# A change to a kernel

A Trainium2 kernel in raw Bass. Each change is traced through the code before it is run; then its result is given, and at the end why.

## The inputs

From the reference program:

~~~python
kernel_name = 'mk_gnn_preln_d1_gnn_r16_8da1f6'
~~~

The reference program's inputs, by name, type and shape:

~~~text
x: float32 [6250, 64]
src: int32 [206250]
dst: int32 [206250]
edge_attr_64: float32 [206250, 64]
L0_gnn_enc_node_w: float32 [64, 64]
L0_gnn_enc_node_b: float32 [64]
L0_gnn_enc_edge_w: float32 [64, 64]
L0_gnn_enc_edge_b: float32 [64]
L0_gnn_ln_g: float32 [4, 64]
L0_gnn_ln_b: float32 [4, 64]
L0_gnn_mlp1_w: float32 [4, 64, 128]
L0_gnn_mlp1_b: float32 [4, 128]
L0_gnn_mlp_ln_g: float32 [4, 128]
L0_gnn_mlp_ln_b: float32 [4, 128]
L0_gnn_mlp2_w: float32 [4, 128, 64]
L0_gnn_mlp2_b: float32 [4, 64]
L0_gnn_t: float32 [4]
~~~

## The kernel

This version passes the check below. Parts that the changes do not touch are left out, as marked.

~~~python
import concourse.bass as bass
from concourse import mybir
from contextlib import ExitStack
N_NODES = 6250
N_EDGES = 206250
C = 64
BANK = 512
C2 = 2 * C
LAYERS = 4
P = 128
STREAMS = 4
LANES = 32
N = 256
W = 2 * N
BLOCKS = N // LANES
CHUNKS = 202
PAIRS = CHUNKS // 2
N2 = 2 * N
# ... lines 19 to 22 left out
QUARTER = CHUNKS * N
EDGE_ROWS = STREAMS * QUARTER
COLS = EDGE_ROWS // P
assert COLS * P == EDGE_ROWS and EDGE_ROWS >= N_EDGES
RUN = N2 + 1
TRACK = 4 * RUN
# ... lines 29 to 31 left out
TILES = -(-N_NODES // P)
GROUP = 7
GROUPS = TILES // GROUP
# ... lines 35 to 37 left out
FIRST = tuple(sum(WIDTHS[:i]) for i in range(NODE_GROUPS))
assert sum(WIDTHS) == TILES and max(WIDTHS) <= GROUP
FIND = 512
FIND_BLOCKS = EDGE_ROWS // FIND
SEEK = TILES + 2
assert FIND_BLOCKS * FIND == EDGE_ROWS
PIECES = 6
TARGETS = 3
EMPTY_ROW = EDGE_ROWS
MERGED_ROW = EDGE_ROWS + 1
STATE_ROWS = MERGED_ROW + TARGETS
HEADS = 2 * LANES
TRACK_PARTS = 16
TRACK_ROWS = HEADS // TRACK_PARTS
EPS_MSG = 1e-7
EPS_LN = 1e-5
BIG = 1e38
def build_program(nc, x, src, dst, dst_blocks, few, ids, attr, enc_w, edge_w, w1, w2, rows, columns, final_row, consts, out):
# ... lines 56 to 59 left out
    ds = bass.ds
# ... lines 61 to 70 left out
    with ctx:
        def sb(name, shape, dt=f32):
            return ctx.enter_context(nc.sbuf_tensor(name, shape, dt))
        def sem(name):
            return ctx.enter_context(nc.semaphore(name))
        cst = sb("cst", [P, 3 * P + TILES + 12])
        ident, down, wrap = (cst[:, P * i:P * i + P] for i in range(3))
        node_ids = cst[:, 3 * P:3 * P + TILES]
        seek_off, head_sign, head_off, head_row_base = (
            cst[:, 3 * P + TILES + 2 * i:3 * P + TILES + 2 * i + 2] for i in range(4))
        head_base = cst[:, 3 * P + TILES + 8:3 * P + TILES + 12]
        encw_s = sb("encw_s", [C + 1, C])
        edgew_s = sb("edgew_s", [P, 4 * P])
        columns_s = sb("columns_s", [P, 6 * LAYERS])
        w1_s = sb("w1_s", [C + 1, C2])
# ... lines 86 to 88 left out
        final_s = sb("final_s", [P, C])
        t_col = sb("t_col", [P, 1])
        bias_col = sb("bias_col", [P, 2])
        mix = sb("mix", [C + 1, C + 1])
# ... lines 93 to 98 left out
        eps_ln = sb("eps_ln", [P, 1])
        dst_i = sb("dst_i", [P, COLS + 1], i32)
        resets_s = sb("resets_s", [P, COLS], bf16)
        few_i = sb("few_i", [P, FIND_BLOCKS - 1 + PIECES], i32)
# ... lines 103 to 105 left out
        ids_i = sb("ids_i", [P, 3], i32)
        ids_f = sb("ids_f", [P, 3])
        seek = sb("seek", [P, SEEK])
        found = sb("found", [P, 2, SEEK])
        block_i = sb("block_i", [P, SEEK], i32)
        find_tmp = sb("find_tmp", [P, 10, SEEK])
        place = sb("place", [P, 4, SEEK], i32)
        end_i = sb("end_i", [P, TILES], i32)
        head_tmp = sb("head_tmp", [P, 5, 2])
        head_at = sb("head_at", [P, 4])
        head_place = sb("head_place", [P, 5, 2], i32)
        head_i = sb("head_i", [P, 4], i32)
        head_row_i = sb("head_row_i", [P, 2], i32)
# ... lines 119 to 127 left out
        track = [sb(f"track{u}", [P, TRACK]) for u in range(2)]
# ... lines 129 to 131 left out
        run = [sb(f"run{s}", [P, 2 * W]) for s in range(2)]
# ... lines 133 to 135 left out
        found_rows = [arena[:, 2048 + FIND * i:2048 + FIND * i + FIND].bitcast(i32) for i in range(GROUP)]
        x_s = sb("x_s", [P, TILES * C])
        h = sb("h", [P, TILES * C])
        tab = sb("tab", [P, TILES * C])
        pre = [sb(f"pre{s}", [P, GROUP * C]) for s in range(2)]
        preT = sb("preT", [C + 1, GROUP * P])
# ... lines 142 to 152 stand in the diff
        stats2 = sb("stats2", [P, GROUP * 6])
        moments2 = sb("moments2", [P, GROUP * 2])
# ... lines 155 to 164 left out
        empty = sb("empty", [1, C2])
        psum = ctx.enter_context(nc.psum_tensor("psum", [P, 8 * BANK], f32))
# ... lines 167 to 171 left out
        tails_ps = psum[0:TARGETS, 4 * BANK:4 * BANK + 6 * P]
        heads_ps = psum[0:TARGETS, 4 * BANK + 6 * P:4 * BANK + 6 * P + 2 * HEADS]
        preT_ps = psum[:, 0:GROUP * P]
        hid_ps = psum[:, 2 * BANK:2 * BANK + GROUP * C2]
        normT_ps = psum[:, 4 * BANK:4 * BANK + GROUP * P]
        conv_ps = psum[:, 6 * BANK:6 * BANK + GROUP * C]
# ... lines 178 to 183 stand in the diff
        dst_in = sem("dst_in")
        seek_in = sem("seek_in")
# ... lines 186 to 191 left out
        set_up = sem("set_up")
        made = sem("made")
        columns_ready = sem("columns_ready")
        prepare_steps = sem("prepare_steps")
        mix_ready = sem("mix_ready")
        mixed = sem("mixed")
# ... lines 198 to 215 left out
        rows_stored = [sem(f"rows_stored{s}") for s in range(2)]
        track_stored = [sem(f"track_stored{s}") for s in range(2)]
# ... lines 218 to 224 stand in the diff
        head_ready = sem("head_ready")
        carry_ready = sem("carry_ready")
# ... lines 227 to 259 left out
        enc = {k: sem("enc_" + k) for k in ("stats", "var", "dev", "rstd", "shift", "pre", "T", "Tcopy", "mm", "z")}
        pe_passed = sem("pe_passed")
        pool_passed = sem("pool_passed")
# ... lines 263 to 266 left out
        def wait(eng, s, count):
            if not (isinstance(count, int) and count <= 0):
                eng.wait_ge(s, count)
        def hold(eng, passed, s, count):
            if not (isinstance(count, int) and count <= 0):
                eng.wait_ge(s, count)
                eng.sem_inc(passed, 1)
        def chunk_quads(eng, layer, body, tail=2):
# ... lines 275 to 289 left out
        def variances(pairs):
            return pairs[:, :].rearrange("p (t m) -> p t m", m=2)[:, :, 1]
        def means(pairs):
            return pairs[:, :].rearrange("p (t m) -> p t m", m=2)[:, :, 0]
        def halves(columns):
            return columns.rearrange("p (q w) -> p q w", q=2)
        def pairs_before(layer, j, u):
            return SLOT_PAIRS[u] * layer + j
        def table_stores(layer):
            return 16 * (GROUPS + NODE_GROUPS * layer)
        def all_layers(eng, body):
# ... lines 301 to 306 stand in the diff
        def _(sp):
            def load_params(layer):
                sp.dma_start(w1_s[:, :], w1[layer]).then_inc(params_in, 16)
                sp.dma_start(w2_s[:, :], w2[layer]).then_inc(params_in, 16)
                sp.dma_start(rows_s[:, :], rows[layer]).then_inc(params_in, 16)
            def load_attr(m, u):
                wait(sp, product_done, 2 * m - 2)
                sp.dma_start(attr_s[u][:, :], attr[m]).then_inc(attr_in[u], 16)
            def load_resets(m, u):
                sp.dma_start(made_resets[u],
                             resets_v[m].unsqueeze(1).to_broadcast([STREAMS, LANES, N2])).then_inc(reset_in[u], 16)
            def store_products(m, j, u):
                sp.wait_ge(product_copied, 2 * m + 2)
                sp.wait_ge(reset_in[u], 16 * (j + 1))
# ... lines 321 to 339 stand in the diff
            sp.dma_start(state[EMPTY_ROW:EMPTY_ROW + 1, :], empty[:, :]).then_inc(empty_out, 16)
            sp.wait_ge(resets_made, 1)
# ... lines 342 to 351 left out
            with sp.Fori(0, GROUPS) as g:
                sp.wait_ge(enc["z"], g + 1)
                sp.dma_start(table_v[:, ds(g * GROUP, GROUP), :],
                             tab[:, ds(g * GROUP * C, GROUP * C)].rearrange("p (t c) -> p t c", c=C)).then_inc(table_out, 16)
            store_products(2, 1, 0)
            load_attr(4, 0)
            def layer_body(layer):
                def store_rows(n, m, u):
                    sp.wait_ge(rows_ready, n + 2)
                    sp.dma_start(state_v[m], rows_out[u][:, :]).then_inc(rows_stored[u], 16)
                def pair(n, m, j, u):
                    known = isinstance(j, int)
                    after = u if known and m + 2 >= PAIRS else m + 2
                    if isinstance(layer, int):
                        if not known or m + 2 < PAIRS:
                            sp.wait_ge(product_out[u], 16 * (j + 2))
                        if not known or m + LEAD + 1 < PAIRS:
                            load_resets(m + LEAD + 1, u)
                        if not known or m + LEAD < PAIRS:
                            store_products(m + LEAD, j + 1 + u, 1 - u)
                        if not known or m + LEAD + 2 < PAIRS:
                            load_attr(m + LEAD + 2, 1 - u)
                    final = isinstance(m, int) and m == PAIRS - 1
                    if not (isinstance(m, int) and m == 0):
                        store_rows(n - 2, m - 1, 1 - u)
                    sp.wait_ge(scanned, n + 2)
                    if not final:
                        load_edges(after, u)
                    sp.dma_start(tracks_v[m], track[u][LANES:LANES + HEADS, :]).then_inc(track_stored[u], 16)
                    if final:
                        store_rows(n, m, u)
                        load_edges(after, u)
                pair_quads(sp, layer, pair, tail=LEAD + 2 if isinstance(layer, int) else 3)
                sp.wait_ge(merged_ready, layer + 1)
                sp.dma_start(state[MERGED_ROW:MERGED_ROW + TARGETS, :], merged[:, :]).then_inc(merged_stored, 16)
                for i in range(NODE_GROUPS):
                    sp.wait_ge(tab_ready, layer * NODE_GROUPS + i + 1)
                    sp.dma_start(table_v[:, FIRST[i]:FIRST[i] + WIDTHS[i], :],
                                 tab[:, tiles(i, C)].rearrange("p (t c) -> p t c", c=C)).then_inc(table_out, 16)
# ... lines 391 to 400 left out
            sp.dma_start(out, arena[:, 0:TILES * C]).then_inc(out_stored, 16)
# ... lines 402 to 408 left out
            sp.wait_ge(resets_out, 16)
        @block.gpsimd
# ... lines 411 to 417 stand in the diff
            def layer_body(layer):
                hold(pool, pool_passed, table_out, table_stores(layer))
                def chunk(n, k, j, i, last):
                    u, st = i // 2, i % 2
                    if st == 0:
                        hold(pool, pool_passed, idx_ready, PAIRS * layer + (2 if isinstance(k, int) and k == 0 else 2 * j + u + 1))
                    for b in range(BLOCKS):
                        at = W * st + C * b
# ... lines 426 to 432 left out
                if isinstance(layer, int):
                    pool.wait_ge(head_ready, 1)
# ... lines 435 to 440 left out
                for i in range(2):
                    pool.indirect_dma_start(
                        head_rows[:, C2 * i:C2 * i + C2], None, state[0:EDGE_ROWS, :],
                        bass.IndirectOffsetOnAxis(ap=head_row_i[0:TARGETS, i:i + 1], axis=0)).then_inc(heads_in, 16)
                hold(pool, pool_passed, empty_out, 16)
                if isinstance(layer, int):
                    pool.wait_ge(end_ready, 1)
                hold(pool, pool_passed, merged_stored, 16 * (layer + 1))
                for i in range(NODE_GROUPS):
                    for tile in range(FIRST[i], FIRST[i] + WIDTHS[i]):
                        pool.indirect_dma_start(
                            ends[:, tile, :], None, state,
                            bass.IndirectOffsetOnAxis(ap=end_i[:, tile:tile + 1], axis=0)).then_inc(ends_part[i], 16)
            all_layers(pool, layer_body)
        @block.tensor
        def _(pe):
            def products(n, j, u, st):
                if st == 0:
                    pe.wait_ge(attr_in[u], 16 * (j + 1))
                wait(pe, product_copied, n)
                for q in range(2):
                    for half in range(2):
                        at, col = N2 * half + N * st, P * (2 * q + half)
# ... lines 464 to 496 stand in the diff
                    with pe.Fori(2, QUADS) as j:
                        for i in range(4):
# ... lines 499 to 504 stand in the diff
                    pe.matmul(tails_ps[:, P * i:P * i + P], tails[:, i:i + 1].to_broadcast([P, TARGETS]), ident,
                              start=True, stop=True)
                hold(pe, pe_passed, head_done, layer + 1)
                for q in range(2):
                    last = pe.matmul(heads_ps[:, HEADS * q:HEADS * q + HEADS],
                                     head_m[:, q:q + 1].to_broadcast([HEADS, TARGETS]), ident[0:HEADS, 0:HEADS],
# ... lines 511 to 519 left out
                def hidden(i):
                    n = layer * NODE_GROUPS + i
                    pe.wait_ge(preT_copied, n + 1)
                    wait(pe, norm_ready, n)
# ... lines 524 to 534 left out
                def conv(i):
                    n = layer * NODE_GROUPS + i
                    pe.wait_ge(normT_ready, n + 1)
                    wait(pe, h_added, n)
# ... lines 539 to 551 left out
            all_layers(pe, layer_body)
        @block.scalar
# ... lines 554 to 589 stand in the diff
                copy_products(0, n % 2)
            def layer_body(layer):
                def copy_idx(m, u):
                    act.activation(idx_s[u][:, :], idx_all[:, ds(m * 2 * BLOCKS, 2 * BLOCKS)], ACT.Copy).then_inc(idx_ready, 1)
                def messages(n, j, i):
                    s, u, st = i % 2, i // 2, i % 2
                    act.wait_ge(summed, n + 1)
                    if st == 0:
                        wait(act, track_stored[u], 16 * pairs_before(layer, j, u))
                    for q in range(2):
                        at = RUN * q + N * st
                        last = act.activation(message[u][:, at:at + N], turned[s][:, N * q:N * q + N], ACT.Relu,
                                              bias=bias_col[:, q:q + 1])
                    last.then_inc(message_done, 1)
                def logits(n, i):
                    s, u, st = i % 2, i // 2, i % 2
                    act.wait_ge(message_done, n + 1)
                    act.activation(halves(logit[s]), halves(message[u])[:, :, N * st:N * st + N], ACT.Copy,
                                   scale=t_col[:, :]).then_inc(logit_done, 1)
# ... lines 609 to 672 left out
                def relu_norm(i):
# ... lines 674 to 676 left out
                    act.activation(normT[:, 0:WIDTHS[i] * P], normT_ps[:, 0:WIDTHS[i] * P], ACT.Relu,
                                   bias=w2_s[:, C + 1:C + 2], scale=w2_s[:, C:C + 1]).then_inc(normT_ready, 1)
                def spread_h(i):
                    n = layer * NODE_GROUPS + i
                    act.wait_ge(var2_ready, n + 1)
                    act.activation(dev2[:, 0:WIDTHS[i]], variances(moments2)[:, 0:WIDTHS[i]], ACT.Sqrt,
                                   bias=eps_ln[:, :]).then_inc(dev2_ready, 1)
# ... lines 684 to 694 left out
            all_layers(act, layer_body)
        @block.vector
# ... lines 697 to 712 stand in the diff
            v.tensor_scalar(piece_bias[:, :], piece_dst, ids_f[:, 2:3], None, ALU.is_equal).then_inc(seek_steps, 1)
            v.tensor_tensor(head_tmp[:, 0, :], piece_dst[:, 4:6], piece_dst[:, 1:3], ALU.not_equal).then_inc(seek_steps, 1)
            v.wait_ge(seek_steps, 4)
            v.tensor_tensor(piece_bias[:, 4:6], piece_bias[:, 4:6], head_tmp[:, 0, :], ALU.mult).then_inc(seek_steps, 1)
# ... lines 717 to 722 stand in the diff
                    v.wait_ge(seek_steps, 6 + max(t - 1, 0))
                    v.tensor_scalar((norm, square_junk)[t % 2][:, 0:FIND_BLOCKS - 1], lasts, seek[:, t:t + 1], 0.0, ALU.is_le, ALU.add,
                                    accum_out=found[:, 0, t:t + 1]).then_inc(seek_steps, 1)
                v.wait_ge(seek_steps, 6 + group[-1] + 1)
# ... lines 727 to 740 stand in the diff
                v.tensor_tensor(apart, arena[:, 1:COLS + 1], arena[:, 0:COLS], ALU.not_equal).then_inc(set_up, 1)
# ... lines 742 to 862 stand in the diff
                steps = 2 * layer
                v.tensor_scalar(t_col[:, :], columns_s[:, ds(layer * 6 + 4, 1)], 1.0, None, ALU.mult)
                v.tensor_tensor(bias_col[:, :], columns_s[:, ds(layer * 6, 2)], columns_s[:, ds(layer * 6 + 2, 2)],
                                ALU.add).then_inc(columns_ready, 1)
                hold(v, dve_passed, columns_ready, layer + 1)
                v.tensor_scalar(mix[0:C, C:C + 1], columns_s[0:C, ds(layer * 6 + 5, 1)], EPS_MSG, None, ALU.add).then_inc(mix_ready, 1)
# ... lines 869 to 871 left out
                v.tensor_scalar(mean_junk[:, C:C2], b2_row, -1.0 / C, 0.0, ALU.mult, ALU.add,
                                accum_out=neg_means[:, 1:2]).then_inc(prepare_steps, 1)
# ... lines 874 to 876 left out
                hold(v, dve_passed, mixed, layer + 1)
                v.tensor_scalar(mean_junk[0:C + 1, :], small_ps[0:C + 1, 0:C2], -1.0 / C2, 0.0, ALU.mult, ALU.add,
                                accum_out=neg_means[0:C + 1, 2:3]).then_inc(prepare_steps, 1)
# ... lines 880 to 885 stand in the diff
                    v.transpose(turned[s].rearrange("p (q b e) -> p b q e", q=2, e=LANES),
# ... lines 887 to 893 left out
                def run_maxima(n, j, i):
# ... lines 895 to 900 left out
                    for q in range(2):
                        at = RUN * q + N * st + 1
# ... lines 903 to 969 left out
                def leave(k):
# ... lines 971 to 976 stand in the diff
                k = CLOSE - 1
# ... lines 978 to 1112 left out
    at = [QUARTER * i for i in range(STREAMS)]
    pieces = dst[[at[1] - 1, at[1], at[3] - 1, at[3], at[2] - 1, at[2]]]
    few = np.concatenate([dst[FIND - 1:-FIND:FIND], pieces])[None]
    ids = np.zeros((P, 3), np.int32)
# ... lines 1117 to 1129 left out
    lane = np.arange(P)
# ... lines 1131 to 1135 left out
    consts = np.concatenate([
        np.eye(P), np.eye(P, k=1), wrap, lane[:, None] + P * np.arange(TILES)[None],
        both(-1.0 * first_head, full(0)),
        both(np.where(first_head, -1, 1), full(1)),
        both(np.where(first_head, at[2] - 1, -at[2] - 1), full(-at[2] - 1)),
        both(full(N2), full(2 * N2)),
# ... lines 1142 to 1148 left out
    columns = np.concatenate([
        on_lanes(incoming_beta), on_lanes(per_layer(g["enc_edge_b"])), wide(g["t"][:, None])[:, None, :, 0], on_channels[:, None]], axis=1)
# ... lines 1151 to 1174 left out
~~~

## The check

Each version is built for the chip and then run in the instruction-level simulator with its race detector on. The run must end, and the outputs must be finite and agree with the reference within bounds. A version can fail by a data race, a semaphore race, a deadlock, NaN or inf, wrong values, a read of memory that it has not written, or a refusal by the build. The simulator fills memory that was never written with NaN and refuses most reads of bytes that still belong to an earlier tile.

## Change 1, to the kernel above

~~~diff
--- before.py
+++ after.py
@@ -142,11 +142,14 @@
         norm = sb("norm", [P, GROUP * C2])
         normT = sb("normT", [P, GROUP * C2])
         square_junk = sb("square_junk", [P, GROUP * C2])
-        stats = sb("stats", [P, GROUP * 6])
-        moments = sb("moments", [P, GROUP * 2])
-        dev = sb("dev", [P, GROUP])
-        rstd = sb("rstd", [P, GROUP])
-        shift = sb("shift", [P, GROUP])
+        stats = sb("stats", [P, TILES * 6])
+        moments = sb("moments", [P, TILES * 2])
+        dev = sb("dev", [P, TILES])
+        rstd = sb("rstd", [P, TILES])
+        shift = sb("shift", [P, TILES])
+        shifted_s = sb("shifted_s", [P, 2 * TILES])
+        seek_half = sb("seek_half", [P, SEEK])
+        count_junk = [sb(f"count_junk{s}", [P, FIND], bf16) for s in range(2)]
         square_sum = sb("square_sum", [P, GROUP])
         dev1 = sb("dev1", [P, GROUP])
         rstd1 = sb("rstd1", [P, GROUP])
@@ -178,6 +181,9 @@
         small_ps = psum[:, 7 * BANK:8 * BANK]
         quot_ps = psum[:, 7 * BANK:7 * BANK + GROUP * C]
         gamma_ps = psum[:, 7 * BANK + GROUP * C:8 * BANK]
+        encT_ps = [psum[0:C, 2 * BANK * s:2 * BANK * s + GROUP * P] for s in range(2)]
+        encT = [preT, normT[0:C + 1, :]]
+        enc_ps = [conv_ps, psum[:, 4 * BANK:4 * BANK + GROUP * C]]
         const_in = sem("const_in")
         params_in = sem("params_in")
         x_in = sem("x_in")
@@ -218,7 +224,10 @@
         seek_steps = sem("seek_steps")
         block_found = sem("block_found")
         block_in = [sem(f"block_in{i}") for i in range(GROUP)]
-        counted = sem("counted")
+        counted_dve = sem("counted_dve")
+        counted_act = sem("counted_act")
+        columns_in = sem("columns_in")
+        halves_ready = sem("halves_ready")
         shifted = sem("shifted")
         end_steps = sem("end_steps")
         end_ready = sem("end_ready")
@@ -301,6 +310,14 @@
             body(0)
             with eng.Fori(1, LAYERS) as layer:
                 body(layer)
+        def group_of(g):
+            return range(GROUP * g, min(GROUP * g + GROUP, SEEK))
+        def counts_until(t):
+            g = t // GROUP
+            done = sum(len(group_of(i)) for i in range(g % 2, g, 2)) + t - GROUP * g + 1
+            return (counted_dve if g % 2 else counted_act), done
+        counts_dve = sum(len(group_of(g)) for g in range(1, GROUPS + 1, 2))
+        counts_act = SEEK - counts_dve
         def tiles(i, width):
             return slice(FIRST[i] * width, (FIRST[i] + WIDTHS[i]) * width)
         @block.sync
@@ -321,19 +338,19 @@
                 sp.dma_start(edge_rows[m], made_s[u][:, :]).then_inc(product_out[u], 16)
             def load_edges(m, u):
                 sp.dma_start(edges[u][:, :], edge_rows[m]).then_inc(edges_in[u], 16)
+            sp.dma_start(few_i[:, :], few.to_broadcast([P, FIND_BLOCKS - 1 + PIECES])).then_inc(seek_in, 16)
+            sp.dma_start(ids_i[:, :], ids).then_inc(seek_in, 16)
+            sp.dma_start(cst[:, :], consts).then_inc(seek_in, 16)
             sp.dma_start(edgew_s[:, :], edge_w).then_inc(const_in, 16)
             load_attr(0, 0)
+            sp.dma_start(x_s[:, :], x).then_inc(x_in, 16)
             load_attr(1, 1)
-            sp.dma_start(few_i[:, :], few.to_broadcast([P, FIND_BLOCKS - 1 + PIECES])).then_inc(seek_in, 16)
-            sp.dma_start(ids_i[:, :], ids).then_inc(seek_in, 16)
-            sp.dma_start(cst[:, :], consts).then_inc(const_in, 16)
-            sp.dma_start(x_s[:, :], x).then_inc(x_in, 16)
             sp.dma_start(encw_s[:, :], enc_w).then_inc(const_in, 16)
+            sp.dma_start(columns_s[:, :], columns).then_inc(columns_in, 16)
+            sp.dma_start(final_s[:, :], final_row).then_inc(columns_in, 16)
+            load_params(0)
             sp.dma_start(dst_i[:, :], dst).then_inc(dst_in, 16)
-            sp.dma_start(columns_s[:, :], columns).then_inc(const_in, 16)
-            sp.dma_start(final_s[:, :], final_row).then_inc(const_in, 16)
             sp.dma_start(idx_all[:, :], src).then_inc(idx_in, 16)
-            load_params(0)
             for u in range(2):
                 load_attr(2 + u, u)
             sp.wait_ge(made, 1)
@@ -411,7 +428,8 @@
         def _(pool):
             for t in range(SEEK):
                 hold(pool, pool_passed, block_found, t // GROUP + 1)
-                hold(pool, pool_passed, counted, t - GROUP + 1)
+                if t >= GROUP:
+                    hold(pool, pool_passed, *counts_until(t - GROUP))
                 pool.indirect_dma_start(
                     found_rows[t % GROUP], None, dst_blocks,
                     bass.IndirectOffsetOnAxis(ap=block_i[:, t:t + 1], axis=0)).then_inc(block_in[t % GROUP], 16)
@@ -464,33 +482,45 @@
                         last = pe.matmul(made_ps[:, N * q:N * q + N], edgew_s[:, col:col + P], attr_s[u][:, at:at + N],
                                          start=(half == 0), stop=(half == 1))
                 last.then_inc(product_done, 1)
-            pe.wait_ge(const_in, 80)
+            pe.wait_ge(const_in, 32)
+            pe.wait_ge(seek_in, 48)
             for n in range(4):
                 products(n, 0, n // 2, n % 2)
-            with pe.Fori(0, GROUPS) as g:
-                hold(pe, pe_passed, enc["pre"], g + 1)
+            def encode_turn(g):
+                pe.wait_ge(enc["pre"], g + 1)
+                wait(pe, enc["Tcopy"], g - 1)
                 for i in range(GROUP):
-                    last = pe.transpose(preT_ps[0:C, P * i:P * i + P], pre[0][:, C * i:C * i + C], ident)
+                    last = pe.transpose(encT_ps[g % 2][:, P * i:P * i + P], pre[g % 2][:, C * i:C * i + C], ident)
                 last.then_inc(enc["T"], 1)
+            def encode_product(g):
                 pe.wait_ge(enc["Tcopy"], g + 1)
+                wait(pe, enc["z"], g - 1)
                 for i in range(GROUP):
-                    last = pe.matmul(conv_ps[:, C * i:C * i + C], preT[:, P * i:P * i + P], encw_s[:, :],
+                    last = pe.matmul(enc_ps[g % 2][:, C * i:C * i + C], encT[g % 2][:, P * i:P * i + P], encw_s[:, :],
                                      start=True, stop=True)
                 last.then_inc(enc["mm"], 1)
+            def mix_weights(layer):
+                pe.wait_ge(mix_ready, layer + 1)
+                hold(pe, pe_passed, params_in, 48 * (layer + 1))
+                pe.matmul(small_ps[0:C + 1, 0:C2], mix[:, :], w1_s[:, :], start=True, stop=True).then_inc(mixed, 1)
+            encode_turn(0)
+            for g in range(GROUPS):
+                if g + 1 < GROUPS:
+                    encode_turn(g + 1)
+                encode_product(g)
+                if g == 2:
+                    mix_weights(0)
             for n in range(4, 6):
                 products(n, 1, 0, n % 2)
-            pe.wait_ge(counted, SEEK)
+            pe.wait_ge(counted_dve, counts_dve)
+            pe.wait_ge(halves_ready, 1)
             for i in range(2):
                 pe.matmul(small_ps[:, TILES * i:TILES * i + TILES], down, found[:, i, 0:TILES], start=True, stop=False,
                           skip_group_check=True)
                 last = pe.matmul(small_ps[:, TILES * i + 1:TILES * i + TILES], wrap, found[:, i, 0:TILES - 1], start=False,
                                  stop=True, skip_group_check=True)
             last.then_inc(shifted, 1)
-            pe.wait_ge(end_ready, 1)
             def layer_body(layer):
-                pe.wait_ge(mix_ready, layer + 1)
-                hold(pe, pe_passed, params_in, 48 * (layer + 1))
-                pe.matmul(small_ps[0:C + 1, 0:C2], mix[:, :], w1_s[:, :], start=True, stop=True).then_inc(mixed, 1)
                 if isinstance(layer, int):
                     products(6, 1, 1, 0)
                     products(7, 1, 1, 1)
@@ -499,6 +529,8 @@
                             products(4 * j + i, j, i // 2, i % 2)
                     for n in range(4 * QUADS, CHUNKS):
                         products(n, QUADS, 0, n % 2)
+                else:
+                    mix_weights(layer)
                 pe.wait_ge(weights_ready, layer + 1)
                 hold(pe, pe_passed, tail_ready, layer + 1)
                 for i in range(6):
@@ -554,36 +586,55 @@
         def _(act):
             def copy_products(u, st):
                 act.activation(made_s[u][:, W * st:W * st + W], made_ps, ACT.Copy).then_inc(product_copied, 1)
+            def count_in_block(t):
+                counted, done = counts_until(t)
+                act.wait_ge(block_in[t % GROUP], 16 * (t // GROUP + 1))
+                wait(act, counted, done - 2)
+                act.activation(count_junk[done % 2][:, :], found_rows[t % GROUP], ACT.Sign, bias=seek_half[:, t:t + 1],
+                               scale=-1.0, accum_out=found[:, 1, t:t + 1]).then_inc(counted, 1)
+            def encode_norm(g):
+                wait(act, enc["T"], g - 1)
+                for i in range(GROUP):
+                    t = g * GROUP + i
+                    last = act.activation(pre[g % 2][:, C * i:C * i + C], x_s[:, C * t:C * t + C], ACT.Relu,
+                                          bias=shift[:, t:t + 1], scale=rstd[:, t:t + 1])
+                last.then_inc(enc["pre"], 1)
+            def encode_copy(g):
+                act.wait_ge(enc["T"], g + 1)
+                wait(act, enc["mm"], g - 1)
+                act.activation(encT[g % 2][0:C, :], encT_ps[g % 2], ACT.Copy).then_inc(enc["Tcopy"], 1)
+            def encode_table(g):
+                act.wait_ge(enc["mm"], g + 1)
+                act.activation(tab[:, g * GROUP * C:(g + 1) * GROUP * C], enc_ps[g % 2], ACT.Copy).then_inc(enc["z"], 1)
+            act.wait_ge(made, 1)
             for n in range(4):
                 act.wait_ge(product_done, n + 1)
                 copy_products(n // 2, n % 2)
-            act.wait_ge(made, 1)
-            def encode_dev(g):
-                act.wait_ge(enc["var"], g + 1)
-                act.activation(dev[:, :], variances(moments), ACT.Sqrt, bias=eps_ln[:, :]).then_inc(enc["dev"], 1)
-            def encode_norm(g):
-                act.wait_ge(enc["shift"], g + 1)
-                for i in range(GROUP):
-                    last = act.activation(pre[0][:, C * i:C * i + C], x_s[:, ds(g * GROUP * C + i * C, C)], ACT.Relu,
-                                          bias=shift[:, i:i + 1], scale=rstd[:, i:i + 1])
-                last.then_inc(enc["pre"], 1)
-            def encode_tail(g, last):
-                if not last:
-                    encode_dev(g + 1)
-                act.wait_ge(enc["T"], g + 1)
-                act.activation(preT[0:C, :], preT_ps[0:C, :], ACT.Copy).then_inc(enc["Tcopy"], 1)
-                if not last:
+                for t in range(2 * n, min(2 * n + 2, GROUP)):
+                    count_in_block(t)
+            act.wait_ge(enc["var"], 1)
+            act.activation(dev[:, :], variances(moments), ACT.Sqrt, bias=eps_ln[:, :]).then_inc(enc["dev"], 1)
+            act.wait_ge(enc["shift"], 1)
+            encode_norm(0)
+            encode_norm(1)
+            encode_copy(0)
+            for g in range(1, GROUPS):
+                if g + 1 < GROUPS:
                     encode_norm(g + 1)
-                act.wait_ge(enc["mm"], g + 1)
-                act.activation(tab[:, ds(g * GROUP * C, GROUP * C)], conv_ps, ACT.Copy).then_inc(enc["z"], 1)
-            encode_dev(0)
-            encode_norm(0)
-            with act.Fori(0, GROUPS - 1) as g:
-                encode_tail(g, False)
-            encode_tail(GROUPS - 1, True)
+                encode_copy(g)
+                encode_table(g - 1)
+                if 1 <= g <= 3:
+                    for t in range(2 * GROUP + (0, 2, 5)[g - 1], 2 * GROUP + (2, 5, 7)[g - 1]):
+                        count_in_block(t)
+                if 4 <= g <= 6:
+                    for t in range(4 * GROUP + (0, 2, 5)[g - 4], 4 * GROUP + (2, 5, 7)[g - 4]):
+                        count_in_block(t)
+            encode_table(GROUPS - 1)
             act.wait_ge(idx_in, 16)
             for u in range(2):
                 act.activation(idx_s[u][:, :], idx_all[:, 2 * BLOCKS * u:2 * BLOCKS * u + 2 * BLOCKS], ACT.Copy).then_inc(idx_ready, 1)
+            for t in group_of(6):
+                count_in_block(t)
             for n in range(4, 6):
                 act.wait_ge(product_done, n + 1)
                 act.wait_ge(product_out[0], 16)
@@ -697,16 +748,12 @@
         def _(v):
             v.memset(eps_ln[:, :], EPS_LN)
             v.memset(preT[C:C + 1, :], 1.0)
+            v.memset(normT[C:C + 1, :], 1.0)
             v.memset(empty[:, 0:C], 1.0)
-            v.memset(empty[:, C:C2], -EPS_MSG)
-            v.memset(h[:, :], 0.0)
-            for u in range(2):
-                v.memset(track[u][:, :], 0.0)
-            v.memset(run[1][:, :], 0.0).then_inc(made, 1)
-            v.wait_ge(seek_in, 32)
+            v.memset(empty[:, C:C2], -EPS_MSG).then_inc(made, 1)
+            v.wait_ge(seek_in, 48)
             v.tensor_copy(few_f[:, :], few_i[:, :])
             v.tensor_copy(ids_f[:, :], ids_i[:, :]).then_inc(seek_steps, 1)
-            v.wait_ge(const_in, 80)
             v.tensor_copy(seek[:, 0:TILES], node_ids)
             v.wait_ge(seek_steps, 1)
             v.tensor_tensor(seek[:, TILES:SEEK], ids_f[:, 0:2], seek_off, ALU.add).then_inc(seek_steps, 1)
@@ -717,6 +764,7 @@
             v.wait_ge(seek_steps, 5)
             v.tensor_scalar(piece_bias[:, :], piece_bias[:, :], BIG, -BIG, ALU.mult, ALU.add).then_inc(seek_steps, 1)
             v.wait_ge(seek_steps, 6)
+            v.tensor_scalar(seek_half[:, :], seek[:, :], 0.5, None, ALU.add)
             v.tensor_copy(mix[:, :], ident[0:C + 1, 0:C + 1])
             def find_blocks(group):
                 for t in group:
@@ -727,14 +775,13 @@
                 v.tensor_copy(block_i[:, group[0]:group[-1] + 1], found[:, 0, group[0]:group[-1] + 1]).then_inc(block_found, 1)
             def count_in_blocks(group):
                 for t in group:
+                    counted, done = counts_until(t)
                     v.wait_ge(block_in[t % GROUP], 16 * (t // GROUP + 1))
-                    wait(v, counted, t - 1)
-                    v.tensor_scalar(run[0][:, FIND * (t % 2):FIND * (t % 2) + FIND], found_rows[t % GROUP], seek[:, t:t + 1], 0.0, ALU.is_le, ALU.add,
+                    wait(v, counted, done - 2)
+                    v.tensor_scalar(run[0][:, FIND * (done % 2):FIND * (done % 2) + FIND], found_rows[t % GROUP], seek[:, t:t + 1], 0.0, ALU.is_le, ALU.add,
                                     accum_out=found[:, 1, t:t + 1]).then_inc(counted, 1)
-            def group_of(g):
-                return range(GROUP * g, min(GROUP * g + GROUP, SEEK))
             def mark_resets():
-                apart = tab[:, 0:COLS]
+                apart = h[:, 0:COLS]
                 v.wait_ge(dst_in, 16)
                 v.tensor_copy(arena[:, 0:COLS + 1], dst_i[:, :]).then_inc(set_up, 1)
                 v.wait_ge(set_up, 1)
@@ -742,121 +789,7 @@
                 v.wait_ge(set_up, 2)
                 v.tensor_scalar(resets_s[:, :], apart, -BIG, None, ALU.mult).then_inc(resets_made, 1)
                 v.wait_ge(resets_made, 1)
-            find_blocks(group_of(0))
-            mark_resets()
-            v.wait_ge(x_in, 16)
-            for g in range(GROUPS):
-                for i in range(GROUP):
-                    at = (g * GROUP + i) * C
-                    last = v.bn_stats(stats[:, 6 * i:6 * i + 6], x_s[:, at:at + C])
-                last.then_inc(enc["stats"], 1)
-                v.wait_ge(enc["stats"], g + 1)
-                for i in range(GROUP):
-                    last = v.bn_aggr(moments[:, 2 * i:2 * i + 2], stats[:, 6 * i:6 * i + 6])
-                last.then_inc(enc["var"], 1)
-                find_blocks(group_of(g + 1))
-                v.wait_ge(enc["dev"], g + 1)
-                wait(v, enc["pre"], g)
-                v.reciprocal(rstd[:, :], dev[:, :]).then_inc(enc["rstd"], 1)
-                v.wait_ge(enc["rstd"], g + 1)
-                v.scalar_tensor_tensor(shift[:, :], means(moments), -1.0, rstd[:, :], ALU.mult,
-                                       ALU.mult).then_inc(enc["shift"], 1)
-                count_in_blocks(group_of(g))
-            count_in_blocks(group_of(GROUPS))
-            v.wait_ge(enc["pre"], GROUPS)
-            v.tensor_tensor(x_s[:, :].rearrange("p (t c) -> p t c", c=C), x_s[:, :].rearrange("p (t c) -> p t c", c=C),
-                            final_s[:, :].unsqueeze(1).to_broadcast([P, TILES, C]), ALU.add)
-            q1, q2, q3 = (float(QUARTER * i) for i in range(1, 4))
-            v.wait_ge(counted, SEEK)
-            end_count = 0
-            def step(instruction):
-                instruction.then_inc(end_steps, 1)
-            upto_all = find_tmp[:, 0, :]
-            upto, first, last_in, first_in, odd, even_at, odd_at, row, part, has = (find_tmp[:, i, 0:TILES] for i in range(10))
-            v.scalar_tensor_tensor(upto_all, found[:, 0, :], float(FIND), found[:, 1, :], ALU.mult, ALU.add).then_inc(end_steps, 1)
-            v.wait_ge(end_steps, 1)
-            at, sign, off, low, lane = (head_tmp[:, i, :] for i in range(5))
-            v.tensor_scalar(at, upto_all[:, TILES:SEEK], q1, q3, ALU.max, ALU.min).then_inc(end_steps, 1)
-            v.wait_ge(end_steps, 2)
-            v.tensor_tensor(at, at, head_sign, ALU.mult).then_inc(end_steps, 1)
-            v.wait_ge(end_steps, 3)
-            v.tensor_tensor(at, at, head_off, ALU.add).then_inc(end_steps, 1)
-            v.wait_ge(end_steps, 4)
-            at_i, pair_i, low_i, lane_i, block_at = (head_place[:, i, :] for i in range(5))
-            v.tensor_copy(at_i, at).then_inc(end_steps, 1)
-            v.wait_ge(end_steps, 5)
-            v.tensor_scalar(pair_i, at_i, 9, None, ALU.logical_shift_right)
-            v.tensor_scalar(low_i, at_i, N2 - 1, None, ALU.bitwise_and)
-            v.tensor_scalar(lane_i, at_i, LANES - 1, None, ALU.bitwise_and)
-            v.tensor_scalar(block_at, at_i, 5, 2 * BLOCKS - 1, ALU.logical_shift_right, ALU.bitwise_and).then_inc(end_steps, 1)
-            v.wait_ge(end_steps, 6)
-            v.tensor_copy(at, pair_i)
-            v.tensor_copy(low, low_i)
-            v.tensor_copy(lane, lane_i)
-            v.tensor_copy(off, block_at).then_inc(end_steps, 1)
-            v.wait_ge(end_steps, 7)
-            v.scalar_tensor_tensor(head_at[:, :], at[:, 0:1].to_broadcast([P, 4]), float(TRACK_ROWS * TRACK), head_base, ALU.mult, ALU.add)
-            v.scalar_tensor_tensor(lane, lane, float(2 * BLOCKS), off, ALU.mult, ALU.add).then_inc(end_steps, 1)
-            v.wait_ge(end_steps, 8)
-            v.tensor_tensor(head_at[:, :], head_at[:, :], low[:, 0:1].to_broadcast([P, 4]), ALU.add)
-            v.scalar_tensor_tensor(at, at, float(STREAMS * N2), lane, ALU.mult, ALU.add).then_inc(end_steps, 1)
-            v.wait_ge(end_steps, 9)
-            v.tensor_copy(head_i[:, :], head_at[:, :])
-            v.tensor_tensor(at, at, head_row_base, ALU.add).then_inc(end_steps, 1)
-            v.wait_ge(end_steps, 10)
-            v.tensor_copy(head_row_i[:, :], at).then_inc(head_ready, 1)
-            v.wait_ge(shifted, 1)
-            v.tensor_copy(has, small_ps[:, TILES:2 * TILES]).then_inc(end_steps, 1)
-            v.wait_ge(end_steps, 11)
-            v.scalar_tensor_tensor(first, small_ps[:, 0:TILES], float(FIND), has, ALU.mult, ALU.add)
-            v.tensor_scalar(last_in, upto, q1, None, ALU.is_gt).then_inc(end_steps, 1)
-            v.wait_ge(end_steps, 12)
-            v.scalar_tensor_tensor(odd, upto, q2, last_in, ALU.is_gt, ALU.subtract)
-            v.scalar_tensor_tensor(last_in, upto, q2, last_in, ALU.is_gt, ALU.add)
-            v.tensor_scalar(first_in, first, q1, None, ALU.is_ge)
-            v.tensor_tensor(has, upto, first, ALU.is_gt).then_inc(end_steps, 1)
-            v.wait_ge(end_steps, 13)
-            v.scalar_tensor_tensor(odd, upto, q3, odd, ALU.is_gt, ALU.subtract)
-            v.scalar_tensor_tensor(last_in, upto, q3, last_in, ALU.is_gt, ALU.add)
-            v.scalar_tensor_tensor(first_in, first, q2, first_in, ALU.is_ge, ALU.add).then_inc(end_steps, 1)
-            v.wait_ge(end_steps, 14)
-            v.scalar_tensor_tensor(first_in, first, q3, first_in, ALU.is_ge, ALU.add)
-            v.scalar_tensor_tensor(even_at, last_in, -float(QUARTER), upto, ALU.mult, ALU.add)
-            v.scalar_tensor_tensor(odd_at, last_in, float(QUARTER), first, ALU.mult, ALU.subtract).then_inc(end_steps, 1)
-            v.wait_ge(end_steps, 15)
-            v.tensor_tensor(odd_at, odd_at, even_at, ALU.subtract).then_inc(end_steps, 1)
-            v.wait_ge(end_steps, 16)
-            v.scalar_tensor_tensor(odd_at, odd_at, float(QUARTER), odd, ALU.add, ALU.mult).then_inc(end_steps, 1)
-            v.wait_ge(end_steps, 17)
-            v.scalar_tensor_tensor(even_at, odd_at, -1.0, even_at, ALU.add, ALU.add).then_inc(end_steps, 1)
-            v.wait_ge(end_steps, 18)
-            at_i, pair_i, lane_i, block_at = (place[:, i, 0:TILES] for i in range(4))
-            v.tensor_copy(at_i, even_at).then_inc(end_steps, 1)
-            v.wait_ge(end_steps, 19)
-            v.tensor_scalar(pair_i, at_i, 9, None, ALU.logical_shift_right)
-            v.tensor_scalar(lane_i, at_i, LANES - 1, None, ALU.bitwise_and)
-            v.tensor_scalar(block_at, at_i, 5, 2 * BLOCKS - 1, ALU.logical_shift_right, ALU.bitwise_and).then_inc(end_steps, 1)
-            v.wait_ge(end_steps, 20)
-            v.tensor_copy(odd, pair_i)
-            v.tensor_copy(odd_at, lane_i)
-            v.tensor_copy(even_at, block_at).then_inc(end_steps, 1)
-            v.wait_ge(end_steps, 21)
-            v.scalar_tensor_tensor(row, odd, float(STREAMS * N2 // N2), last_in, ALU.mult, ALU.add)
-            v.scalar_tensor_tensor(even_at, odd_at, float(2 * BLOCKS), even_at, ALU.mult, ALU.add)
-            v.tensor_tensor(part, first_in, last_in, ALU.is_ge).then_inc(end_steps, 1)
-            v.wait_ge(end_steps, 22)
-            v.scalar_tensor_tensor(row, row, float(N2), even_at, ALU.mult, ALU.add)
-            v.tensor_tensor(odd, first_in, last_in, ALU.is_lt).then_inc(end_steps, 1)
-            v.wait_ge(end_steps, 23)
-            v.tensor_tensor(row, row, part, ALU.mult)
-            v.scalar_tensor_tensor(odd, first_in, float(MERGED_ROW), odd, ALU.add, ALU.mult).then_inc(end_steps, 1)
-            v.wait_ge(end_steps, 24)
-            v.tensor_tensor(row, row, odd, ALU.add).then_inc(end_steps, 1)
-            v.wait_ge(end_steps, 25)
-            v.scalar_tensor_tensor(row, row, -float(EMPTY_ROW), has, ALU.add, ALU.mult).then_inc(end_steps, 1)
-            v.wait_ge(end_steps, 26)
-            v.tensor_scalar(end_i[:, :], row, float(EMPTY_ROW), None, ALU.add).then_inc(end_ready, 1)
-            def layer_body(layer):
+            def prepare(layer):
                 v.memset(maxima[0][:, 0:1], -BIG)
                 v.memset(maxima[0][:, RUN:RUN + 1], -BIG).then_inc(carry_ready, 1)
                 hold(v, dve_passed, carry_ready, layer + 1)
@@ -880,6 +813,139 @@
                 hold(v, dve_passed, prepare_steps, steps + 2)
                 v.tensor_scalar(w1c_s[:, :], small_ps[0:C + 1, 0:C2], neg_means[0:C + 1, 2:3], None, ALU.add).then_inc(weights_ready, 1)
                 hold(v, dve_passed, weights_ready, layer + 1)
+            find_blocks(group_of(0))
+            find_blocks(group_of(1))
+            v.wait_ge(x_in, 16)
+            for t in range(TILES):
+                last = v.bn_stats(stats[:, 6 * t:6 * t + 6], x_s[:, C * t:C * t + C])
+            last.then_inc(enc["stats"], 1)
+            v.wait_ge(enc["stats"], 1)
+            for t in range(TILES):
+                last = v.bn_aggr(moments[:, 2 * t:2 * t + 2], stats[:, 6 * t:6 * t + 6])
+            last.then_inc(enc["var"], 1)
+            find_blocks(group_of(2))
+            v.wait_ge(enc["dev"], 1)
+            v.reciprocal(rstd[:, :], dev[:, :]).then_inc(enc["rstd"], 1)
+            v.wait_ge(enc["rstd"], 1)
+            v.scalar_tensor_tensor(shift[:, :], means(moments), -1.0, rstd[:, :], ALU.mult, ALU.mult).then_inc(enc["shift"], 1)
+            count_in_blocks(group_of(1))
+            find_blocks(group_of(3))
+            mark_resets()
+            find_blocks(group_of(4))
+            for u in range(2):
+                v.memset(track[u][:, :], 0.0)
+            v.memset(run[1][:, :], 0.0).then_inc(set_up, 1)
+            v.wait_ge(columns_in, 32)
+            v.wait_ge(set_up, 3)
+            count_in_blocks(group_of(3))
+            find_blocks(group_of(5))
+            find_blocks(group_of(6))
+            prepare(0)
+            count_in_blocks(group_of(5))
+            find_blocks(group_of(7))
+            v.memset(h[:, :], 0.0)
+            count_in_blocks(group_of(7))
+            v.wait_ge(counted_act, counts_act)
+            for g in range(0, GROUPS, 2):
+                signs = found[:, 1, GROUP * g:GROUP * g + GROUP]
+                last = v.tensor_scalar(signs, signs, 0.5, FIND / 2.0, ALU.mult, ALU.add)
+            last.then_inc(halves_ready, 1)
+            q1, q2, q3 = (float(QUARTER * i) for i in range(1, 4))
+            v.wait_ge(shifted, 1)
+            v.tensor_copy(shifted_s[:, :], small_ps[:, 0:2 * TILES]).then_inc(halves_ready, 1)
+            def find_ends():
+                v.wait_ge(halves_ready, 2)
+                upto_all = find_tmp[:, 0, :]
+                upto, first, last_in, first_in, odd, even_at, odd_at, row, part, has = (find_tmp[:, i, 0:TILES] for i in range(10))
+                v.scalar_tensor_tensor(upto_all, found[:, 0, :], float(FIND), found[:, 1, :], ALU.mult, ALU.add).then_inc(end_steps, 1)
+                v.wait_ge(end_steps, 1)
+                at, _, off, low, lane = (head_tmp[:, i, :] for i in range(5))
+                v.tensor_scalar(at, upto_all[:, TILES:SEEK], q1, q3, ALU.max, ALU.min).then_inc(end_steps, 1)
+                v.wait_ge(end_steps, 2)
+                v.tensor_tensor(at, at, head_sign, ALU.mult).then_inc(end_steps, 1)
+                v.wait_ge(end_steps, 3)
+                v.tensor_tensor(at, at, head_off, ALU.add).then_inc(end_steps, 1)
+                v.wait_ge(end_steps, 4)
+                at_i, pair_i, low_i, lane_i, block_at = (head_place[:, i, :] for i in range(5))
+                v.tensor_copy(at_i, at).then_inc(end_steps, 1)
+                v.wait_ge(end_steps, 5)
+                v.tensor_scalar(pair_i, at_i, 9, None, ALU.logical_shift_right)
+                v.tensor_scalar(low_i, at_i, N2 - 1, None, ALU.bitwise_and)
+                v.tensor_scalar(lane_i, at_i, LANES - 1, None, ALU.bitwise_and)
+                v.tensor_scalar(block_at, at_i, 5, 2 * BLOCKS - 1, ALU.logical_shift_right, ALU.bitwise_and).then_inc(end_steps, 1)
+                v.wait_ge(end_steps, 6)
+                v.tensor_copy(at, pair_i)
+                v.tensor_copy(low, low_i)
+                v.tensor_copy(lane, lane_i)
+                v.tensor_copy(off, block_at).then_inc(end_steps, 1)
+                v.wait_ge(end_steps, 7)
+                v.scalar_tensor_tensor(head_at[:, :], at[:, 0:1].to_broadcast([P, 4]), float(TRACK_ROWS * TRACK), head_base, ALU.mult, ALU.add)
+                v.scalar_tensor_tensor(lane, lane, float(2 * BLOCKS), off, ALU.mult, ALU.add).then_inc(end_steps, 1)
+                v.wait_ge(end_steps, 8)
+                v.tensor_tensor(head_at[:, :], head_at[:, :], low[:, 0:1].to_broadcast([P, 4]), ALU.add)
+                v.scalar_tensor_tensor(at, at, float(STREAMS * N2), lane, ALU.mult, ALU.add).then_inc(end_steps, 1)
+                v.wait_ge(end_steps, 9)
+                v.tensor_copy(head_i[:, :], head_at[:, :])
+                v.tensor_tensor(at, at, head_row_base, ALU.add).then_inc(end_steps, 1)
+                v.wait_ge(end_steps, 10)
+                v.tensor_copy(head_row_i[:, :], at).then_inc(head_ready, 1)
+                v.tensor_copy(has, shifted_s[:, TILES:2 * TILES]).then_inc(end_steps, 1)
+                v.wait_ge(end_steps, 11)
+                v.scalar_tensor_tensor(first, shifted_s[:, 0:TILES], float(FIND), has, ALU.mult, ALU.add)
+                v.tensor_scalar(last_in, upto, q1, None, ALU.is_gt).then_inc(end_steps, 1)
+                v.wait_ge(end_steps, 12)
+                v.scalar_tensor_tensor(odd, upto, q2, last_in, ALU.is_gt, ALU.subtract)
+                v.scalar_tensor_tensor(last_in, upto, q2, last_in, ALU.is_gt, ALU.add)
+                v.tensor_scalar(first_in, first, q1, None, ALU.is_ge)
+                v.tensor_tensor(has, upto, first, ALU.is_gt).then_inc(end_steps, 1)
+                v.wait_ge(end_steps, 13)
+                v.scalar_tensor_tensor(odd, upto, q3, odd, ALU.is_gt, ALU.subtract)
+                v.scalar_tensor_tensor(last_in, upto, q3, last_in, ALU.is_gt, ALU.add)
+                v.scalar_tensor_tensor(first_in, first, q2, first_in, ALU.is_ge, ALU.add).then_inc(end_steps, 1)
+                v.wait_ge(end_steps, 14)
+                v.scalar_tensor_tensor(first_in, first, q3, first_in, ALU.is_ge, ALU.add)
+                v.scalar_tensor_tensor(even_at, last_in, -float(QUARTER), upto, ALU.mult, ALU.add)
+                v.scalar_tensor_tensor(odd_at, last_in, float(QUARTER), first, ALU.mult, ALU.subtract).then_inc(end_steps, 1)
+                v.wait_ge(end_steps, 15)
+                v.tensor_tensor(odd_at, odd_at, even_at, ALU.subtract).then_inc(end_steps, 1)
+                v.wait_ge(end_steps, 16)
+                v.scalar_tensor_tensor(odd_at, odd_at, float(QUARTER), odd, ALU.add, ALU.mult).then_inc(end_steps, 1)
+                v.wait_ge(end_steps, 17)
+                v.scalar_tensor_tensor(even_at, odd_at, -1.0, even_at, ALU.add, ALU.add).then_inc(end_steps, 1)
+                v.wait_ge(end_steps, 18)
+                at_i, pair_i, lane_i, block_at = (place[:, i, 0:TILES] for i in range(4))
+                v.tensor_copy(at_i, even_at).then_inc(end_steps, 1)
+                v.wait_ge(end_steps, 19)
+                v.tensor_scalar(pair_i, at_i, 9, None, ALU.logical_shift_right)
+                v.tensor_scalar(lane_i, at_i, LANES - 1, None, ALU.bitwise_and)
+                v.tensor_scalar(block_at, at_i, 5, 2 * BLOCKS - 1, ALU.logical_shift_right, ALU.bitwise_and).then_inc(end_steps, 1)
+                v.wait_ge(end_steps, 20)
+                v.tensor_copy(odd, pair_i)
+                v.tensor_copy(odd_at, lane_i)
+                v.tensor_copy(even_at, block_at).then_inc(end_steps, 1)
+                v.wait_ge(end_steps, 21)
+                v.scalar_tensor_tensor(row, odd, float(STREAMS * N2 // N2), last_in, ALU.mult, ALU.add)
+                v.scalar_tensor_tensor(even_at, odd_at, float(2 * BLOCKS), even_at, ALU.mult, ALU.add)
+                v.tensor_tensor(part, first_in, last_in, ALU.is_ge).then_inc(end_steps, 1)
+                v.wait_ge(end_steps, 22)
+                v.scalar_tensor_tensor(row, row, float(N2), even_at, ALU.mult, ALU.add)
+                v.tensor_tensor(odd, first_in, last_in, ALU.is_lt).then_inc(end_steps, 1)
+                v.wait_ge(end_steps, 23)
+                v.tensor_tensor(row, row, part, ALU.mult)
+                v.scalar_tensor_tensor(odd, first_in, float(MERGED_ROW), odd, ALU.add, ALU.mult).then_inc(end_steps, 1)
+                v.wait_ge(end_steps, 24)
+                v.tensor_tensor(row, row, odd, ALU.add).then_inc(end_steps, 1)
+                v.wait_ge(end_steps, 25)
+                v.scalar_tensor_tensor(row, row, -float(EMPTY_ROW), has, ALU.add, ALU.mult).then_inc(end_steps, 1)
+                v.wait_ge(end_steps, 26)
+                v.tensor_scalar(end_i[:, :], row, float(EMPTY_ROW), None, ALU.add).then_inc(end_ready, 1)
+            def add_final():
+                v.wait_ge(enc["pre"], GROUPS)
+                v.tensor_tensor(x_s[:, :].rearrange("p (t c) -> p t c", c=C), x_s[:, :].rearrange("p (t c) -> p t c", c=C),
+                                final_s[:, :].unsqueeze(1).to_broadcast([P, TILES, C]), ALU.add)
+            def layer_body(layer):
+                if not isinstance(layer, int):
+                    prepare(layer)
                 def turn_edges(n, j, i):
                     s, u, st = i % 2, i // 2, i % 2
                     v.wait_ge(rows_in[i], 16 * BLOCKS * (pairs_before(layer, j, u) + 1))
@@ -971,6 +1037,9 @@
                     turn_sums(*here(k))
                 for i in range(4):
                     chunk(layer * CHUNKS + i, i, 0, i)
+                if isinstance(layer, int):
+                    find_ends()
+                    add_final()
                 with v.Fori(1, (CHUNKS - 6) // 4) as j:
                     for i in range(4):
                         chunk(layer * CHUNKS + 4 * j + i, 4 * j + i, j, i)
~~~

### Trace

1. Hunks in order.
 - Buffers: `stats`, `moments`, `dev`, `rstd`, `shift` grow to all 49 tiles; `shifted_s`, `seek_half` and two bf16 `count_junk` are new.
 - PSUM views: `encT_ps` in banks 0-1 and 2-3, `enc_ps` in banks 6 and 4; `encT` is `preT` and `normT[0:C + 1, :]`.
 - Semaphores: `counted` splits into `counted_dve` and `counted_act`; `columns_in` and `halves_ready` are new.
 - Helpers: `group_of`, `counts_until`, the two totals.
 - Sync loads are reordered; Pool waits through `counts_until`.
 - PE: two-deep encoder, `mix_weights(0)` after g == 2, no `end_ready` wait.
 - ACT: counts even groups with Sign, encodes unrolled.
 - DVE: memsets move, `prepare` is hoisted, odd groups counted, halves repaired, `find_ends` and `add_final` move into layer 0.

2. Space and shapes. Growth per partition is 42*11*4 = 1848, plus 392, 204 and 2048: 4492 bytes. The total cannot be formed from the printed allocations. `normT` is 896 wide and GROUP*P = 896, so `encT[1]` fits. An encoder output is 448 fp32, inside one bank.

3. Counts. TILES = 49, GROUPS = 7, SEEK = 51. Odd groups 1, 3, 5, 7 hold 7+7+7+2 = 23; `counts_act` = 28. t=0 gives (act, 1); t=14 gives (act, 8); t=21 gives (dve, 8); t=48 gives (act, 28); t=50 gives (dve, 23). Each engine counts its groups in rising order, so values match. `wait(..., done - 2)` protects the two-slot junk on each side. Pool's hold runs for t = 7..50, 44 times, the same number as when `t - GROUP + 1` first exceeded 0.

4. Load semaphores. `const_in` gets `edgew_s` and `encw_s`: 32, awaited as 32. `seek_in` gets few, ids, cst: 48, awaited by DVE and PE. `columns_in` gets 32, awaited before `prepare(0)` and `add_final`. All waits are for full totals, so the Trainium skill's warning on the DMA page about partial counts on a shared semaphore does not bite.

5. Can the searching pipeline deadlock with `mix_weights(0)`? PE runs T0, T1, P0, T2, P1, T3, P2, then blocks on `mix_ready`; T = 4 and mm = 3. ACT first counts blocks 0..6 between product copies, then norms 0, 1 and copy 0. At g=1: norm2, copy1, table0, counts 14, 15. At g=2: norm3, copy2, table1, counts 16..18. At g=3: norm4 (T>=3), copy3 (T>=4), table2 (mm>=3), counts 19, 20. copy4 is the first that needs T>=5, behind the mix.
 DVE before `prepare(0)` needs groups 1 and 3. Blocks 7..13 wait for ACT counts 0..6; blocks 14..20 for DVE counts 7..13; blocks 21..27 for ACT counts 14..20, reached at g=3. So DVE arrives at `prepare(0)`, raises `mix_ready`, PE answers `mixed`. The cycle does not close.

6. After the mix: ACT counts 28..34 at g=4..6, freeing DVE group 5 (slots freed by 28..34). Blocks 42..48 wait for DVE 35..41; ACT counts them after `encode_table(6)`. Blocks 49, 50 wait for ACT 42, 43, which DVE group 7 then counts. `find_blocks` 5 and 6 precede `prepare(0)`, and 7 follows group 5, so `block_found` always arrives. This side terminates too. `dst` and `load_params(0)` are issued before Sync waits on anything from DVE.

7. Encoder buffers. `encode_turn(g)` waits `Tcopy >= g - 1`, so copy g-2 has left that bank pair. `encode_product(g)` waits `z >= g - 1`, so table g-2 is out. `encode_copy(g)` waits `mm >= g - 1`, so the product that read that `encT` is finished. `encode_norm(g)` waits `T >= g - 1`, freeing `pre[g % 2]`. The ones rows of both `encT` halves are memset before `made`, which ACT awaits. At g=6, bank 4 still carries table 5 when PE may begin `products(4)`; that only matters if `made_ps` lies in bank 4, and its definition is left out. Products 0..3 are copied before norm0 on ACT, hence before `encode_turn(0)`.

8. Is the Sign count right? Sign(-dst + seek + 0.5) is +1 for dst <= seek and -1 otherwise, never 0 for integers. The sum is 2c - 512, and `0.5, FIND / 2.0` gives c. The repair covers groups 0, 2, 4, 6, columns 0..6, 14..20, 28..34, 42..48, exactly those of ACT, after `counted_act` 28. Columns 49, 50 are DVE's and need none. `seek_half` is written ahead of `find_blocks(0)`; `block_found`, Pool and `block_in` order it before ACT's read. The int32 input is converted to fp32 by the engine, and ids below 2^24 stay exact; the accumulator target is fp32 `found`.

9. Shift matmul: PE waits `counted_dve` 23 and `halves_ready` 1. All writers of `found` precede these. `small_ps` from the mix was consumed by `prepare(0)`, earlier in DVE. The result moves to `shifted_s` after `shifted`. With `end_ready` gone from PE, could bank 7 be overwritten before the copy? The next printed writers are `mix_weights(1)`, behind `mix_ready` 2, and work behind `tail_ready`; both come from later DVE work. `find_ends` waits `halves_ready` 2 and Pool still waits `head_ready` and `end_ready`.

10. Moved memsets. `apart` now lies in `h[:, 0:1616]`, because ACT may be writing `tab`; `resets_made` is awaited before `h` is zeroed. `set_up` reaches 3: copy, compare, `run[1]`; the wait for 3 also covers `track`. ACT writes `message` only after `summed`, from later DVE work. Zeroing `h` precedes the group 7 counts and `shifted` chain, well before layer use. `run[0]` is still the DVE junk, 1024 wide.

11. `prepare(0)` now overlaps live `found_rows`, arena columns 2048..5631. Whether `maxima` or `mean_junk` shares them is in left-out lines. PE also raises `pe_passed` seven times fewer; no printed line waits for it.

12. `add_final` waits `enc["pre"]` 7, so ACT has read all of `x_s`; `final_s` is covered by `columns_in`. Its next printed dependency is none before layer end.

13. No printed line fails. The riskiest accesses are the shared `encT` and bank 4 of the encoder, closed by the `g - 1` waits of step 7 except for the unseen place of `made_ps`; the possible deadlock at `mix_weights(0)` is closed by T = 4 and mm = 3 at g=3. The forecast is a pass, with residual risk of a race through an unseen alias.

Verdict before the run: it passes the check (chance of passing: 73 in 100).

### Result

The version passed the check. It also gave the right result on a Trainium2 chip.

## Why change 1 passed

A near version failed with a data race:

~~~text
RaceCondition: Single-core race (core 0)
WRITE(tab) without proper synchronization with prior op WRITE(tab) which is Activation instruction #36, but this WRITE is only synchronized with Activation instructions through #12.
Prior Instruction I-2651 : ACT Activation wait:S[enc_mm]>=1 out=[dt.float32@tab_set:[[3136, 128], [1, 448]]] in=[dt.float32@psum_set+3072:[[4096, 128], [1, 448]], 0, 1, 0] func=ActivationFunctionType.Copy  update:S[enc_z]++1
[cut]
~~~

From that version to this one:

~~~diff
--- before.py
+++ after.py
@@ -782,5 +782,5 @@
                                     accum_out=found[:, 1, t:t + 1]).then_inc(counted, 1)
             def mark_resets():
-                apart = tab[:, 0:COLS]
+                apart = h[:, 0:COLS]
                 v.wait_ge(dst_in, 16)
                 v.tensor_copy(arena[:, 0:COLS + 1], dst_i[:, :]).then_inc(set_up, 1)
~~~

The easiest place to break was the scratch of `mark_resets`. Before the change it ran ahead of `enc["shift"]`, which ACT awaited before `encode_norm(0)`. So `apart = tab[:, 0:COLS]` was finished before any encoder table was written to `tab`.

The change moves `mark_resets` after `enc["shift"]`, while ACT is already encoding. The near version kept `tab`, and its message names the pair. The prior write waits `S[enc_mm]>=1` and covers 448 columns of `tab`: it is `encode_table(0)`. Those columns lie inside the 1616 of `apart`.

The counts agree. Four product copies, seven counts and the Sqrt make ACT #12, the last one that DVE's wait on `enc["dev"]` covers. Two norms (14), one copy, a third norm (7), a copy and the table make #36. No wait ahead of that write on the vector queue reaches #36.

In the passing version `apart = h[:, 0:COLS]`. No printed ACT encoder line writes `h`, and `v.memset(h[:, :], 0.0)` comes after `v.wait_ge(resets_made, 1)`, so the last read of `apart` is over. The rule, that two writers of the same columns of one buffer on different engines need a semaphore path between them, is in the message; the Trainium skill's architecture page also calls unsynchronised access to the same memory a hazard.

The trace in hindsight. The forecast was right, and step 10 held the deciding fact: "`apart` now lies in `h[:, 0:1616]`, because ACT may be writing `tab`", with `resets_made` awaited before `h` is zeroed. Step 13 ranked `encT`, bank 4 and the mix cycle as the risks instead.

Step 9 is false in naming "work behind `tail_ready`" as a printed writer of bank 7: the matmuls printed there write `tails_ps` and `heads_ps`, 896 columns from `4 * BANK`, in banks 4 and 5.

Steps 7 (place of `made_ps`) and 11 (aliases of `maxima`, `mean_junk`) rested on left-out lines. The pass shows that no alias there raced in the simulator, and the chip gave the right result. The deadlock doubt of steps 5 and 6 is settled.

To carry over. When a setup block that borrows another engine's output buffer as scratch is moved past the semaphore that releases that engine, check that a wait still orders the two writes, and that the new scratch buffer is cleared only after its last read.
